# A change to a kernel

A Trainium2 kernel in raw Bass. Each change is traced through the code before it is run; then its result is given, and at the end why.

## The inputs

From the reference program:

~~~python
kernel_name = 'mk_prb_d2_jaxref_r2_f0c7f4'
~~~

The reference program's inputs, by name, type and shape:

~~~text
L0_attn_x: float32 [2, 4096, 512]
L0_attn_w1_w: float32 [512, 512]
L0_attn_w1_b: float32 [512]
L0_attn_v1_w: float32 [512, 512]
L0_attn_v1_b: float32 [512]
L0_attn_w2_w: float32 [512, 512]
L0_attn_w2_b: float32 [512]
L0_attn_conv_w: float32 [512, 1, 3]
L0_attn_A: float32 [512, 16]
L0_attn_B_ssm: float32 [512, 16]
L0_attn_C_ssm: float32 [512, 16]
L0_attn_D_ssm: float32 [512]
L0_ffn_weight: float32 [512, 512]
L0_ffn_bias: float32 [512]
L1_attn_Wq: float32 [512, 512]
L1_attn_bq: float32 [512]
L1_attn_Wk: float32 [512, 512]
L1_attn_bk: float32 [512]
L1_attn_Wv: float32 [512, 512]
L1_attn_bv: float32 [512]
L1_attn_gamma: float32 [512]
L1_attn_beta: float32 [512]
L1_ffn_W_r: float32 [512, 512]
L1_ffn_W_k: float32 [512, 512]
L1_ffn_W_v: float32 [512, 512]
L1_ffn_mu_r: float32 [512]
L1_ffn_mu_k: float32 [512]
~~~

## The kernel

This version passes the check below. Parts that the changes do not touch are left out, as marked.

~~~python
import concourse.bass as bass
from concourse import mybir
P = 128
F32 = mybir.dt.float32
F32R = mybir.dt.float32r
U16 = mybir.dt.uint16
F8 = mybir.dt.float8e4
U32 = mybir.dt.uint32
ALU = mybir.AluOpType
ACT = mybir.ActivationFunctionType
AX = mybir.AxisListType
LN_EPS = 1e-5
QBLOCK = 32
FP6_MAX = 7.5
SCALE_EPS = 1e-30
GRID = 64.0
HEADS = 16
DENOM_EPS = 1e-6
# ... lines 19 to 25 stand in the diff
class Shapes:
    def __init__(self):
        self.B, self.S, self.D = 2, 4096, 512
        self.KT = self.D // P
        self.T = self.B * self.S
        self.NT = self.T // P
        self.GT = 4
        self.GN = self.GT * P
        self.NG = self.T // self.GN
        self.NGB = self.NG // self.B
        self.NTB = self.NT // self.B
        self.NS = 16
        self.NO = self.D // OCTET
        self.NCB = self.S // CHUNK
        self.NCH = self.B * self.NCB
class Stretch:
    begin = {}
    def __init__(self, nc, at, end=SBUF_END):
        self.nc, self.at, self.end = nc, at, end
    def tile(self, name, shape, dt=F32):
        size = 1 if dt == F8 else 4
        for n in shape[1:]:
            size *= n
        step = 256 if size >= 1024 else 32
        at = (self.at + step - 1) // step * step
        self.at = at + size
        assert self.at <= self.end, (name, self.at, self.end)
        self.begin[name] = at
        return self.nc.alloc_sbuf_tensor_at(name, shape, dt, offset=at)
    def split_tile(self, name, shape):
        size = 4
        for n in shape[1:]:
            size *= n
        tile = self.tile(name, [shape[0], 2] + shape[1:], F32R)
        return tile, self.nc.alloc_sbuf_tensor_at(f"{name}_raw", shape, F32, offset=self.at - size)
    def low_tile(self, name, shape):
        tile = self.tile(name, shape, F32R)
        size = 4
        for n in shape[1:]:
            size *= n
        return tile, self.nc.alloc_sbuf_tensor_at(f"{name}_raw", shape, F32, offset=self.at - size)
def load_row(eng, tile, vector):
    return eng.dma_start(tile[:, :], vector.rearrange("(o d) -> o d", o=1).broadcast_to(list(tile.shape)))
def wait_reuse(eng, sem, n, lag, per=1):
# ... lines 70 to 73 left out
def split_products(eng, out, lhs, rhs, first, last, onto=False):
# ... lines 75 to 78 left out
def phase_project(nc, sh, ins, scr, keep, banks, mem):
    KT, D, GT, GN, NG, NGB, NS = sh.KT, sh.D, sh.GT, sh.GN, sh.NG, sh.NGB, sh.NS
    NO, NCB, B = sh.NO, sh.NCB, sh.B
    sb = mem.tile
    RING, TURNED_GROUPS, SQUARE = 6, 2, 32
    def sem(name):
        return nc.alloc_semaphore(name)
# ... lines 86 to 91 left out
    first = [sb(f"b_first{b}", [P, KT, 2, NCB]) for b in range(B)]
# ... lines 93 to 105 left out
    rows = sb("b_rows", [P, 2, GN])
# ... lines 107 to 128 left out
    XB, VB, KB = banks[2:4], banks[4:6], banks[6:8]
    TB = banks[0:2] + banks[6:8]
    ident, mask8, bits = keep["ident"], keep["mask8"], keep["bits"]
    into_t, toep_t, out_pow = keep["into_t"], keep["toep_t"], keep["out_pow"]
# ... lines 133 to 167 left out
        for kt in parts:
# ... lines 169 to 172 left out
    def sync(sp):
        def load_x(g):
            b, q = g // NGB, g % NGB
            tokens = scr["x"][b].rearrange("(u i m) d -> i u m d", u=2, m=CHUNK)
# ... lines 177 to 186 left out
        def store_rows(g):
            sp.wait_ge(rows_set, 2 * (g - 1))
            first = g % (SQUARE // GT) * GT
            for w in range(2):
                for s in range(P // SQUARE):
                    sp.dma_start(scr["rows"][g, w, :, s * SQUARE:(s + 1) * SQUARE],
                                 turned_stats[w][s * SQUARE + first:s * SQUARE + first + GT, :]).then_inc(rows_out, 16)
        def load_rows(g):
# ... lines 195 to 197 left out
            sp.dma_start(rows[:, :, :].rearrange("p w t -> p (w t)"),
                         scr["rows"][g].rearrange("w a i -> (w a i)").rearrange("(o t) -> o t", o=1)
                         .broadcast_to([P, 2 * GN])).then_inc(rows_in, 16)
# ... lines 201 to 207 left out
        tokens = scr["x"][0].rearrange("(u i m) d -> i u m d", u=2, m=CHUNK)
        for t in range(2):
            sp.dma_start(xc[0][:, t, :], tokens[:, t // 2, t % 2, :]).then_inc(x_head[t], 16)
# ... lines 211 to 219 left out
        for g in range(NG):
# ... lines 221 to 234 left out
                        keep["load_first_z"]()
                continue
            if g >= 1:
                store_z(g - 1)
            store_v(g)
            if g == 8:
                sp.wait_ge(k_step, 3)
# ... lines 242 to 248 stand in the diff
                sp.wait_ge(kern_out, 4 * 16)
                k = scr["kern"]
                for c in range(OCTET):
                    one = bass.AP(k.tensor, c * 2 * CHUNK, [[1, CHUNK], [OCTET * 2 * CHUNK, NO], [1, CHUNK]])
                    sp.dma_start(toep_t[c * CHUNK:(c + 1) * CHUNK, :, :], one).then_inc(tab_in, 16)
    def gpsimd(pool):
        def rstd_of(g):
# ... lines 256 to 258 left out
        def power_step(n):
            j, k = (n + 2) // 3, (n + 2) % 3
            if n == 0:
                pool.wait_ge(a_step, 3)
                nc.gpsimd.tensor_scalar(into_t[:, :, :].rearrange("p o s -> p (o s)"), a_cr[:, :], bits[:, 0:1],
                                        bits[:, 4:5], ALU.mult, ALU.add).then_inc(pow_step, 1)
                return
            pool.wait_ge(pow_step, n)
            if k == 0:
                nc.gpsimd.tensor_tensor(a_sq[:, :], a_cr[:, :] if j == 1 else a_sq[:, :],
                                        a_cr[:, :] if j == 1 else a_sq[:, :], ALU.mult).then_inc(pow_step, 1)
            elif k == 1:
                nc.gpsimd.tensor_scalar(a_sel[:, :], a_sq[:, :], bits[:, j:j + 1], bits[:, 4 + j:5 + j],
                                        ALU.mult, ALU.add).then_inc(pow_step, 1)
            else:
                flat = into_t[:, :, :].rearrange("p o s -> p (o s)")
                nc.gpsimd.tensor_tensor(flat, flat, a_sel[:, :], ALU.mult).then_inc(pow_step, 1)
# ... lines 276 to 280 left out
        for kt in range(2):
# ... lines 282 to 291 left out
    def vector(dve):
# ... lines 293 to 320 left out
        def normalise_tokens(g):
            tile = x_stat(g)
            for t in range(GT):
                nc.vector.tensor_scalar(tile[:, t, :], tile[:, t, :], moments[:, t, 0:1], rstd[:, t:t + 1],
                                        ALU.subtract, ALU.mult).then_inc(xn_done, 1)
        def normalise(g):
# ... lines 327 to 330 left out
            for kt in range(KT):
                dve.wait_ge(xn_done, 2 * KT * (g - 1) + kt + 1)
                nc.vector.tensor_tensor(channels(g, kt), channels(g, kt), row(1), ALU.mult).then_inc(xn_done, 1)
# ... lines 334 to 342 left out
        def side_terms(c, kt):
# ... lines 344 to 347 left out
            if q < NGB:
                nc.vector.scalar_tensor_tensor(z[:, kt, ::-1, :], x1_pair(b, q - 1, kt), before, z[:, kt, ::-1, :],
                                               ALU.mult, ALU.add).then_inc(left_done, 1)
                dve.wait_ge(left_done, n)
                nc.vector.scalar_tensor_tensor(z[:, kt, ::-1, :], x1_pair(b, q, kt), behind, z[:, kt, ::-1, :],
                                               ALU.mult, ALU.add).then_inc(right_done, 1)
# ... lines 354 to 356 left out
            nc.vector.scalar_tensor_tensor(z[:, kt, 1, 1:], x1_row(b, 15, kt)[:, 0:NCB - 1], before,
                                           z[:, kt, 1, 1:], ALU.mult, ALU.add).then_inc(left_done, 1)
# ... lines 359 to 361 left out
            nc.vector.scalar_tensor_tensor(z[:, kt, 1, :], x1_row(b, 1, kt), behind, z[:, kt, 1, :],
                                           ALU.mult, ALU.add).then_inc(right_done, 1)
        def state_rates(half):
# ... lines 365 to 375 left out
            nc.vector.tensor_tensor(out_pow[:, :, 0], abc[:, 1, :], abc[:, 2, :], ALU.mult).then_inc(a_step, 1)
        def state_powers(doublings):
            for j in doublings:
                n = 1 << j
                dve.wait_ge(a_step, 6 + 2 * j)
                nc.vector.tensor_tensor(a_cs[:, j + 1, :], a_cs[:, j, :], a_cs[:, j, :], ALU.mult).then_inc(a_step, 1)
# ... lines 382 to 387 left out
            nc.vector.tensor_tensor(out_pow[:, :, CHUNK], out_pow[:, :, 0], a_cs[:, 4, :], ALU.mult).then_inc(a_step, 1)
            nc.vector.tensor_copy(keep["decay"][:, :], a_cs[:, 4, :]).then_inc(a_step, 1)
        def kernel_rows():
            dve.wait_ge(a_step, 16)
            dve.wait_ge(keep["set"], 2)
            for i in range(2):
                dve.wait_ge(k_full, i + 1)
                nc.vector.tensor_copy(kpad[:, i * NO // 2:(i + 1) * NO // 2, CHUNK - 1:2 * CHUNK - 1],
                                      KB[i][0:OCTET, :].rearrange("p (o j) -> p o j", j=CHUNK)).then_inc(k_step, 1)
# ... lines 397 to 429 left out
        for kt in (2, 3):
# ... lines 431 to 433 left out
        for kt in range(KT):
# ... lines 435 to 438 left out
    def scalar(act):
# ... lines 440 to 509 left out
        tokens = scr["x"][0].rearrange("(u i m) d -> i u m d", u=2, m=CHUNK)
        for t in range(2, GT):
            act.dma_start(xc[0][:, t, :], tokens[:, t // 2, t % 2, :]).then_inc(x_head[t], 16)
# ... lines 513 to 520 left out
        for kt in range(KT):
# ... lines 522 to 528 left out
    def tensor(pe):
        def turn_x(g, kt):
# ... lines 531 to 534 left out
            for t in range(GT):
                at = t % 2 * 2 + t // 2
                mm = pe.transpose(TB[kt][:, at * P:(at + 1) * P], x_stat(g)[:, t, kt * P:(kt + 1) * P], ident[:, :])
            mm.then_inc(t_full, 1)
        def body(g):
            x = xt[g % 2]
            for m in range(KT):
                if KT * g + m >= 2:
                    pe.wait_ge(x1_done, KT * g + m - 1)
                for kt in range(KT):
# ... lines 545 to 548 left out
                    mm = split_products(pe, XB[m % 2][:, :], [w1[:, j, kt, m * P:(m + 1) * P] for j in range(2)],
                                        [x[:, j, kt, :] for j in range(2)], kt == 0, kt == KT - 1)
                mm.then_inc(x1_full, 1)
            for m in range(KT):
# ... lines 553 to 556 left out
                for kt in range(KT):
                    if g == 0 and m == 0:
                        pe.wait_ge(w_lo, kt + 1)
                    mm = split_products(pe, VB[m % 2][:, :], [v1[:, j, kt, m * P:(m + 1) * P] for j in range(2)],
                                        [x[:, j, kt, :] for j in range(2)], kt == 0, kt == KT - 1)
                mm.then_inc(v_full, 1)
# ... lines 563 to 565 left out
            if g == 6:
                pe.wait_ge(a_step, 14)
                for i in range(2):
                    pe.matmul(KB[i][0:OCTET, :].rearrange("p (o j) -> p o j", j=CHUNK), mask8[:, :],
                              out_pow[:, i * NO // 2:(i + 1) * NO // 2, 0:CHUNK], start=True, stop=True)\
# ... lines 571 to 574 left out
        pe.wait_ge(vector_set, WARM_SET)
# ... lines 576 to 580 left out
        pe.wait_ge(xn_done, 2)
        multiply_zeros(1)
        pe.wait_ge(const_in, 32)
        for kt in range(KT):
            turn_x(0, kt)
        for g in range(NG):
            body(g)
# ... lines 588 to 594 stand in the diff
    project = keep["project"]
    def sem(name):
# ... lines 597 to 605 stand in the diff
    yo += [areas["late_values"].tile(f"c_y{i}", [P, NCH]) for i in range(Y_FIRST, Y)]
    q_max = first_weight.tile("c_q_max", [P, KT * D // QBLOCK])
    q_scale = first_weight.tile("c_q_scale", [P, KT * D // QBLOCK])
    q_inv = first_weight.tile("c_q_inv", [P, KT * D // QBLOCK])
    gate_one = first_weight.tile("c_gate_one", [P, 1])
    wf_nat = turned_x.tile("c_wf_nat", [P, KT * D])
    q_grid = turned_x.tile("c_q_grid", [P, KT * D], F8)
    w2, wf, wk, wv = late["w2"], late["wf"], late["wk"], late["wv"]
    w2_raw, wk_raw = late["w2_raw"], late["wk_raw"]
    z_in = [sem(f"c_z_in{i}") for i in range(Z // 2)]
    y_stored = [sem(f"c_y_stored{i}") for i in range(Y // 2)]
# ... lines 617 to 623 stand in the diff
    HI = 2 * KT
    q_step, f_turned, f_hi = sem("c_q_step"), sem("c_f_turned"), sem("c_f_hi")
    FB, YB, SB = banks[2:4], banks[4:6], (banks[6:8], banks[0:2])
    into_t, toep_t, out_pow, mask8 = keep["into_t"], keep["toep_t"], keep["out_pow"], keep["mask8"]
    ident = keep["ident"]
    z_of = scr["z"].rearrange("(o c) r n -> o (c r) n", c=OCTET)
    y_of = scr["y"].rearrange("(o c) m n -> o (c m) n", c=OCTET)
    mask4 = keep["mask4"]
    TURN_AT, WEIGHTS_AT, QUANTISE_AT = {24: 0, 26: 1, 28: 2, 30: 3}, 32, 7
# ... lines 633 to 642 stand in the diff
        "weights": (w_lo, 4 * KT), "y_taken": y_done,
    }
    def load_z(o):
        nc.sync.dma_start(zo[o % Z][:, :], z_of[o]).then_inc(z_in[o // 2 % (Z // 2)], 16)
    def load_first_z():
        nc.sync.wait_ge(*project["split"])
        nc.sync.wait_ge(*project["x1"])
        nc.sync.wait_ge(*project["z_head"])
        for h in range(2):
            nc.sync.wait_ge(*project["z_front"][h])
# ... lines 653 to 672 stand in the diff
    def sync(sp):
        project["store_last_v"]()
        sp.wait_ge(*project["v_taken"])
        for o in range(Z_FIRST, NO):
            if o == NO // KT:
# ... lines 678 to 684 stand in the diff
            if o == NO - 4:
                mix["load_front"]()
            if o in MIX_STORE_AT:
                mix["store_scales"](MIX_STORE_AT[o])
            if o in MIX_LOAD_AT:
# ... lines 690 to 713 stand in the diff
                mix["clear_sums"]()
            if o == MIX_BANKS_AT:
                mix["join_biases"]()
            if o in MIX_SCALE_AT:
                mix["scale_q"](MIX_SCALE_AT[o])
        mix["scale_q"](MIX_SCALE_LAST)
# ... lines 720 to 730 stand in the diff
            nc.vector.tensor_tensor(tile[:, 1, kt, :], raw[:, kt, :], tile[:, 0, kt, :].bitcast(F32),
                                    ALU.subtract).then_inc(w_lo, 1)
        NB, NC = KT * D // QBLOCK // 2, KT * D // 2
        def wide(tile, of_half):
            return tile[:, of_half].unsqueeze(2).broadcast_to([P, NB, QBLOCK])
        def quantise_step(i):
            k, part = QUANTISE_STEPS[i]
# ... lines 738 to 740 left out
            if part is not None:
                half, of_half = slice(part * NC, (part + 1) * NC), slice(part * NB, (part + 1) * NB)
                nat, grid = wf_nat[:, half], q_grid[:, half]
                blocks = nat.rearrange("p (b e) -> p b e", e=QBLOCK)
            if k == 0:
                ins_ = nc.vector.tensor_reduce(q_max[:, of_half], blocks, AX.X, ALU.max, apply_absolute_value=True)
            elif k == 1:
                ins_ = nc.vector.tensor_scalar(q_scale[:, :], q_max[:, :], GRID / FP6_MAX, GRID * SCALE_EPS, ALU.mult,
                                               ALU.max)
            elif k == 2:
                ins_ = nc.vector.reciprocal(q_inv[:, :], q_scale[:, :])
            elif k == 3:
                ins_ = nc.vector.tensor_tensor(grid.rearrange("p (b e) -> p b e", e=QBLOCK), blocks,
                                               wide(q_inv, of_half), ALU.mult, saturate=False)
            else:
# ... lines 756 to 762 stand in the diff
        for o in range(NO):
            if o + 1 < NO:
# ... lines 765 to 777 stand in the diff
            if o in MIX_PREPARE_AT:
                mix["prepare_step"](*MIX_PREPARE_AT[o])
            if o in MIX_LOW_AT:
                mix["low_q"](MIX_LOW_AT[o])
            if o == MIX_HEAD_AT:
# ... lines 783 to 789 stand in the diff
        def store(o):
            act.wait_ge(y_done, o + 1)
            act.dma_start(y_of[o], yo[o % Y][:, :]).then_inc(y_stored[o // 2 % (Y // 2)], 16)
        def weight_high(i, kt, tile, raw):
            if kt == 0:
                act.wait_ge(raw_in[i], 16 * KT)
            nc.scalar.activation(tile[:, 0, kt, :], raw[:, kt, :], ACT.Copy).then_inc(w_hi, 1)
        act.wait_ge(*project["x1"])
        act.wait_ge(*project["powers"])
        nc.scalar.activation(gate_one[:, :], keep["neg_half"][:, 0:1], ACT.Sigmoid)
        pieces = [(w2_raw, "L0_attn_w2_w", raw_in[0]), (wk_raw, "L1_attn_Wk", raw_in[1])]
        for o in range(NO):
# ... lines 802 to 806 left out
            if o == WEIGHT_PIECES_AT:
                for h in range(2):
                    act.wait_ge(*project["z"][h])
                    act.wait_ge(*project["v"][h])
                act.wait_ge(*project["powers"])
# ... lines 812 to 821 left out
            if WEIGHTS_AT <= o < WEIGHTS_AT + 2 * KT:
                i, kt = divmod(o - WEIGHTS_AT, KT)
                weight_high(i, kt, *((w2, w2_raw), (wk, wk_raw))[i])
            store(o)
            if MIX_IN_AT <= o < MIX_IN_AT + 3:
                mix["normalise_input"](o - MIX_IN_AT)
            if o == MIX_BANKS_AT + 6:
                mix["set_sums"](0)
                mix["set_keys"](0)
            if o == MIX_HEAD_AT:
                mix["high_front"](0)
            if o in MIX_HIGH_AT:
                mix["high_q"](MIX_HIGH_AT[o])
            if o == NO - 3:
                mix["normalise_input"](3)
            if o >= NO - 2:
# ... lines 838 to 852 stand in the diff
        def turn_weight(kt):
            if kt == 0:
                pe.wait_ge(q_step, len(QUANTISE_STEPS))
            if kt >= 2:
                pe.wait_ge(w_lo, KT + kt - 1)
            for ot in range(KT):
                mm = pe.transpose(FB[kt % 2][:, ot * P:(ot + 1) * P], wf_nat[:, pairs_of(ot, kt)],
                                  ident[:, :])
            mm.then_inc(f_turned, 1)
        pe.wait_ge(*project["v_taken"])
        for p in range(NO // 2):
# ... lines 864 to 871 stand in the diff
                    mix["open_banks"]()
    return sync, gpsimd, vector, scalar, tensor
def phase_mix(nc, sh, ins, scr, keep, banks, areas, late):
    KT, D, NT, NTB, B, NCB, NCH = sh.KT, sh.D, sh.NT, sh.NTB, sh.B, sh.NCB, sh.NCH
    sp, pool, dve, act, pe = nc.sync, nc.gpsimd, nc.vector, nc.scalar, nc.tensor
    tables, second_weight, front, rest = [areas[n].tile for n in ("tables", "second_weight", "tokens", "rest")]
    NBL = D // QBLOCK
    Q, PREP, SQUARE = 4, 4, 32
    HD = D // HEADS
    HP = P // HD
    def sem(name):
        return nc.alloc_semaphore(name)
    w2, wf, wk, wv = late["w2"], late["wf"], late["wk"], late["wv"]
    nat = [tables(f"d_nat{i}", [P, 2, D], F32R) for i in range(Q)]
    kh = [tables(f"d_kh{i}", [P, 2, D], F32R) for i in range(2)]
    kr = [tables(f"d_kr{i}", [P, D]) for i in range(2)]
# ... lines 888 to 941 left out
    BA, BB, BX, BK = banks[0:4]
    BG = banks[4:8]
# ... lines 944 to 971 left out
    def load_x(N):
# ... lines 973 to 976 left out
        rows = scr["x"][b].rearrange("(h i m) d -> h i m d", h=2, m=CHUNK)
        sp.dma_start(xs[N % Q][:, :], rows[h, :, m, :]).then_inc(x_ld[N % Q], 16)
# ... lines 979 to 992 left out
    def store_scales(N):
        sp.wait_ge(square_done, N + 1)
        rows = scr["scales"]
        by_block = bass.AP(rows.tensor, N * SQUARE * P, [[SQUARE, P // SQUARE], [P, SQUARE], [1, SQUARE]])
        sp.dma_start(by_block, square[:, :]).then_inc(scales_out, 16)
    def load_scales(N):
# ... lines 999 to 1003 left out
        rows = scr["scales"]
        spread = bass.AP(rows.tensor, N * SQUARE * P, [[2 * P, NBL // 2], [0, 2 * P // NBL], [1, 2 * P]])
        sp.dma_start(scale_rows[:, N % 2, :, :].rearrange("p k t -> p (k t)"), spread).then_inc(scales_in, 16)
    def turn_q(N):
# ... lines 1008 to 1020 left out
        for N in range(NT + 1):
# ... lines 1022 to 1054 left out
    def clear_sums():
        pool.wait_ge(*keep["project"]["sides"])
# ... lines 1057 to 1062 left out
    def gpsimd(pool):
# ... lines 1064 to 1074 left out
        def root(N):
# ... lines 1076 to 1079 left out
            nc.gpsimd.tensor_scalar(keep["shift1"][:, N:N + 1], keep["rstd1"][:, N:N + 1], moments[N % 2][:, 0:1],
                                    -1.0, ALU.mult, ALU.mult).then_inc(norm_done, 1)
        for parts in FRONT, BEHIND:
            low_u(0, parts)
        pool.wait_ge(sums_set, 1 + B)
# ... lines 1085 to 1093 left out
        for N in range(FILL + 1, NT):
# ... lines 1095 to 1119 left out
    def normalise_input(N):
        act.wait_ge(x_ld[N % Q], N // Q * 16 + 32)
        act.wait_ge(vector_set, SHIFT_SET)
# ... lines 1123 to 1130 left out
        elif N in (1, 2):
# ... lines 1132 to 1194 left out
        for N in range(FILL, NT):
# ... lines 1196 to 1228 left out
        for kt in range(KT):
            layer["plain_high"](kt)
        for kt in range(KT):
            layer["weight_high"](1, kt)
        take_products(B - 1)
    def gate(pair, parts=slice(0, KT)):
# ... lines 1235 to 1238 left out
        nc.vector.tensor_tensor(u_raw[pair % 2][:, parts, :], u_raw[pair % 2][:, parts, :],
                                v_raw[pair % 2][:, parts, :], ALU.mult).then_inc(gated, 1)
# ... lines 1241 to 1245 left out
    def shift_input():
        nc.vector.memset(q_scale[:, NBL:SQUARE], 0.0).then_inc(vector_set, 1)
        nc.vector.scalar_tensor_tensor(shift0[:, :], keep["mean0"][:, :], -1.0, keep["rstd0"][:, :],
                                       ALU.mult, ALU.mult).then_inc(vector_set, 1)
    def prepare_step(N, k):
        tile = xq[N % 3]
        blocks = tile[:, :].rearrange("p (b e) -> p b e", e=QBLOCK)
# ... lines 1253 to 1261 left out
        elif k == 2:
            if N == 0:
                dve.wait_ge(vector_set, SHIFT_SET)
# ... lines 1265 to 1275 left out
    def vector(dve):
# ... lines 1277 to 1308 left out
        def sums_column(b):
            dve.wait_ge(ks_full, b + 1)
            dve.wait_ge(keep["set"], 3)
            for j in range(HP):
                rows = slice(j * HD, (j + 1) * HD)
# ... lines 1314 to 1318 left out
        def values(b):
            dve.wait_ge(kv_full, b + 1)
            dve.wait_ge(ks_done, b + 1)
            for j in range(HP):
                rows = slice(j * HD, (j + 1) * HD)
                for t in range(KT):
                    own = slice(t * P + j * HD, t * P + (j + 1) * HD)
                    nc.vector.scalar_tensor_tensor(keep["kv"][rows, b, t, j * HD:(j + 1) * HD],
                                                   keep["bv_row"][rows, own], ksum[rows, t:t + 1], BA[rows, own],
                                                   ALU.mult, ALU.add).then_inc(kv_done, 1)
# ... lines 1329 to 1345 left out
        for N in range(FILL, NT):
# ... lines 1347 to 1378 left out
        for kt in range(KT):
            layer["plain_low"](kt)
        sums_column(B - 1)
        for kt in range(KT):
            layer["weight_low"](1, kt)
        values(B - 1)
    def turn_in(dst, src, s):
        for kt in range(KT):
            mm = pe.transpose(dst[:, kt * P:(kt + 1) * P], src[:, kt * P:(kt + 1) * P], ident[:, :])
        mm.then_inc(s, 1)
    def open_bank(bank):
        pe.matmul(bank[:, :], w2[:, 0, 0, 0:P], w2[:, 0, 0, :], start=True, stop=True).then_inc(bank_open, 1)
    def open_banks():
        pe.wait_ge(*keep["scan"]["weights"])
        for bank in (BX, BK):
            open_bank(bank)
    mix = {
        "steps": PREP, "tiles_ahead": Q, "load_x": load_x, "load_front": load_front, "clear_sums": clear_sums,
# ... lines 1397 to 1402 left out
    def tensor(pe):
        def parts(tile, kt):
            return [tile[:, j, kt, :] for j in range(2)]
        def outer(M):
# ... lines 1407 to 1415 left out
            for c in range(KT):
                cols = slice(c * P, (c + 1) * P)
                for i, j in ((0, 0), (0, 1), (1, 0)):
                    mm = pe.matmul(BG[c][:, :], s[:, i, cols], r[:, j, :], start=M % NTB == 0 and i == j,
                                   stop=M % NTB == NTB - 1 and i == 1, skip_group_check=True)
            mm.then_inc(outer_done, 1)
        def sums_column(b):
            pe.wait_ge(kacc_done, (b + 1) * NTB)
            for t in range(KT):
                mm = pe.matmul(BA[:, t:t + 1], kacc[b][:, t * P:(t + 1) * P], ones[:, :], start=True, stop=True)
            mm.then_inc(ks_full, 1)
        def values(b):
# ... lines 1428 to 1430 left out
            for t in range(KT):
                cols = slice(t * P, (t + 1) * P)
                for c in range(KT):
                    mm = pe.matmul(BA[:, cols], gt[:, c, cols], wv[:, c, cols], start=(c == 0), stop=(c == KT - 1))
            mm.then_inc(kv_full, 1)
        def forward(N, last):
            pe.wait_ge(x2_set, N + 1)
            pe.wait_ge(q_lo, N + 1)
            for kt in range(KT):
                mm = split_products(pe, sum_bank(N)[:, :], parts(qt[N % 2], kt), parts(wf, kt), False,
                                    last and kt == KT - 1, True)
            return mm
        def scanned(N, channels=range(KT), last=False):
            u, cols = ut[N // 2 % 2], slice(N % 2 * P, (N % 2 + 1) * P)
            for kt in channels:
                mm = split_products(pe, sum_bank(N)[:, :], [u[:, j, kt, cols] for j in range(2)], parts(w2, kt), False,
# ... lines 1447 to 1453 left out
        def keys(M):
            pe.wait_ge(n_lo, M + 1)
            pe.wait_ge(k_set, M + 1)
            for kt in range(KT):
                mm = split_products(pe, keys_bank(M)[:, :], parts(nt[M % 2], kt), parts(wk, kt), False, kt == KT - 1,
                                    True)
            mm.then_inc(k_full, 1)
# ... lines 1461 to 1477 left out
        for N in range(FILL, NT):
# ... lines 1479 to 1509 left out
def phase_second_layer(nc, sh, ins, scr, keep, banks, areas, ahead):
    sp, pool, dve, act, pe = nc.sync, nc.gpsimd, nc.vector, nc.scalar, nc.tensor
    front = keep["mix"]
    KT, D, GT, GN, NG, NGB, NCB, B = sh.KT, sh.D, sh.GT, sh.GN, sh.NG, sh.NGB, sh.NCB, sh.B
    HD = D // HEADS
    HP = P // HD
    KVC = P + HP
    small = areas["tables"].tile
    def over(tile, name, shape, dt=F32, skip=0):
        return nc.alloc_sbuf_tensor_at(name, shape, dt, offset=Stretch.begin[tile] + skip)
    def sem(name):
        return nc.alloc_semaphore(name)
# ... lines 1522 to 1572 left out
    KQB, RVB, CB = [banks[i] for i in (2, 1, 3, 0)], banks[4:6], banks[6:8]
# ... lines 1574 to 1579 left out
    def load_turned(g):
        h, b, q = g % 2, g // NGB, g % NGB
        columns = scr["xnt"].rearrange("(k p) t -> p k t", p=P)
# ... lines 1583 to 1587 left out
        sp.dma_start(xt[h][:, :, NCB:], columns[:, :, g * GN:(g + 1) * GN]).then_inc(xt_ld[h], 16)
        if q:
            sp.dma_start(xt[h][:, :, 0:NCB], columns[:, :, g * GN - NCB:g * GN]).then_inc(xt_ld[h], 16)
        else:
            end = (b + 1) * NGB * GN
            sp.dma_start(xt[h][:, :, 1:NCB], columns[:, :, end - NCB:end - 1]).then_inc(xt_ld[h], 16)
    def sync(sp):
# ... lines 1595 to 1608 left out
        for g in range(NG):
# ... lines 1610 to 1614 left out
            rows = scr["out"][b].rearrange("(h i m) d -> i m h d", h=2, m=CHUNK)
            if g < NG - 1:
                sp.wait_ge(out_done, GT * (g + 1))
                for j in range(2):
                    sp.dma_start(rows[:, 2 * q + j, :, :], x2[h][:, 2 * j:2 * j + 2, :]).then_inc(o_st[h], 16)
            else:
                for t in range(GT):
                    sp.wait_ge(out_done, GT * g + t + 1)
                    sp.dma_start(rows[:, 2 * q + t // 2, t % 2, :], x2[h][:, t, :]).then_inc(o_st[h], 16)
# ... lines 1624 to 1669 left out
    def prev_term(g, m, kt, rest):
# ... lines 1671 to 1674 left out
        if n == 0:
            act.wait_ge(vector_set, RESTS_SET)
# ... lines 1677 to 1753 left out
    def mix_sum(g, m, kt, mu):
        n, at = g * 8 + 4 * m + kt, g * 12 + 8 * m + kt
# ... lines 1756 to 1759 left out
        nc.vector.scalar_tensor_tensor(mixed[kt % 2][:, :], current(g % 2, kt), mu[:, kt:kt + 1],
                                       prev[kt % 2][:, :], ALU.mult, ALU.add).then_inc(mix_done, 1)
# ... lines 1762 to 1771 left out
    def set_rests():
        for tile, mu in ((rest_k, mu_k), (rest_r, mu_r)):
            nc.vector.tensor_scalar(tile[:, :], mu, -1.0, 1.0, ALU.mult, ALU.add).then_inc(vector_set, 1)
    def vector(dve):
        def mix(g, slot, m, kt, mu):
# ... lines 1777 to 1821 left out
        def gated(g, t):
# ... lines 1823 to 1827 left out
            nc.vector.tensor_tensor(ff[t % 2][:, :], RVB[t % 2][:, :], gate[:, t, :], ALU.mult).then_inc(ff_done, 1)
        def attention(g, t):
# ... lines 1830 to 1843 left out
            for c in range(2):
                sums = CB[c][:, 0:2 * KVC].rearrange("p (a x) -> p a x", a=2)[:, :, 0:P]
                nc.vector.tensor_tensor(
                    att[t % 2][:, c * 2 * P:(c + 1) * 2 * P].rearrange("p (a j d) -> p a j d", a=2, j=HP),
                    sums.rearrange("p a (j d) -> p a j d", j=HP),
                    rden[:, c, :, :].unsqueeze(3).broadcast_to([P, 2, HP, HD]), ALU.mult).then_inc(c_done, 1)
        def tile_stats(g, t):
# ... lines 1851 to 1860 left out
            nc.vector.scalar_tensor_tensor(y[t][:, :], y[t][:, :], moments[t % 2][:, 0:1], gamma[:, :],
                                           ALU.subtract, ALU.mult).then_inc(scaled, 1)
        def tile_out(g, h, t):
# ... lines 1864 to 1867 left out
            nc.vector.scalar_tensor_tensor(x2[h][:, t, :], y[t][:, :], rstd[t][:, :], x2[h][:, t, :],
                                           ALU.mult, ALU.add).then_inc(out_done, 1)
# ... lines 1870 to 1872 left out
    def channels_out(g, j, slot, w, done, m):
# ... lines 1874 to 1879 left out
        for kt in range(KT):
# ... lines 1881 to 1884 left out
            mm = split_products(pe, KQB[m][:, :], [w[i][:, kt, m * P:(m + 1) * P] for i in range(2)],
                                [ring[slot][:, i, kt, :] for i in range(2)], kt == 0, kt == KT - 1)
        mm.then_inc(done, 1)
# ... lines 1888 to 1895 left out
    def tensor(pe):
        def tokens_out(t, left, w, parts=None):
            for kt in range(KT):
                if parts is not None:
                    pe.wait_ge(lo_done, parts + kt + 1)
                mm = split_products(pe, RVB[t % 2][:, :], [left[:, i, kt, t * P:(t + 1) * P] for i in range(2)],
                                    [w[i][:, kt, :] for i in range(2)], kt == 0, kt == KT - 1)
            return mm
        def attention(g, t):
# ... lines 1905 to 1907 left out
            for a in range(KT):
                mm = pe.matmul(CB[a // 2][:, a % 2 * KVC:(a % 2 + 1) * KVC], qt[:, a, t * P:(t + 1) * P],
                               keep["kv"][:, b, a, :], start=True, stop=True)
            mm.then_inc(c_full, 1)
# ... lines 1912 to 1977 left out
def two_layer_kernel(nc, ins, out):
    sh = Shapes()
    KT, D, T, NT, NS, NO, B = sh.KT, sh.D, sh.T, sh.NT, sh.NS, sh.NO, sh.B
# ... lines 1981 to 2008 left out
    keep["into_t"] = mem.tile("into_t", [P, NO, NS])
    keep["toep_t"] = mem.tile("toep_t", [P, NO, CHUNK])
    keep["out_pow"] = mem.tile("out_pow", [P, NO, CHUNK + 1])
# ... lines 2012 to 2023 left out
    banks = [nc.alloc_psum_tensor(f"bank{i}", [P, 512], F32) for i in range(8)]
    weight = 4 * KT * D
# ... lines 2026 to 2029 left out
    under = Stretch(nc, SBUF_END - 9 * weight, SBUF_END - 2 * weight)
# ... lines 2031 to 2034 left out
    late["wv_in"] = nc.alloc_semaphore("late_wv_in")
    places = [after_tables, after_tables + 2 * weight, after_tables + 4 * weight, after_tables + 6 * weight,
              after_tables + 8 * weight]
    late_at = SBUF_END - 9 * weight
    project = phase_project(nc, sh, ins, scr, keep, banks, Stretch(nc, after_tables))
    mix_areas = {
        "tables": Stretch(nc, after_ident, places[1]),
        "second_weight": Stretch(nc, places[1], places[2]),
        "tokens": Stretch(nc, places[2], places[4]),
        "rest": Stretch(nc, places[4], late_at),
    }
    mix, mix_ahead = phase_mix(nc, sh, ins, scr, keep, banks, mix_areas, late)
# ... lines 2047 to 2052 stand in the diff
    }, late, mix_ahead)
    layer = phase_second_layer(nc, sh, ins, scr, keep, banks, mix_areas, ahead)
    run_phases(nc, "two_layers", (project, scan, mix, layer))
def kernel(**inputs):
    import numpy as np
    import concourse.bacc as bacc
    from concourse.bass_utils import run_bass_kernel_spmd
    nc = bacc.Bacc("TRN2", target_bir_lowering=False, num_devices=1)
    arrays, ins = {}, {}
    raw = {name: np.ascontiguousarray(inputs[name]) for name in INPUTS}
    KT, OCT, NS = 4, 64, 16
# ... lines 2064 to 2070 stand in the diff
        turned = raw[name].T
        if name == "L0_attn_v1_w":
            turned = turned[:, paired]
        if name == "L0_attn_w2_w":
            turned = turned[paired]
        laid[name] = turned.reshape(KT, P, 512).transpose(1, 0, 2)
    laid["cols"] = np.concatenate([per_partition(raw[n][paired] if n == "L0_attn_v1_b" else raw[n]) for n in COLUMNS]
                                  + [per_partition(raw["L0_attn_conv_w"])], axis=1)
    laid["x_turned"] = raw["L0_attn_x"].reshape(2, 256, 8, 2, KT, P).transpose(0, 2, 5, 4, 3, 1).reshape(16, P, KT, 512)
    rows = raw["L0_attn_A"].reshape(OCT, OCTET, NS).transpose(1, 0, 2)
    laid["a_rows"] = np.repeat(rows[:, None], CHUNK, axis=1).reshape(P, OCT * NS)
    laid["abc"] = np.stack([by_state(raw[n]) for n in ("L0_attn_A", "L0_attn_B_ssm", "L0_attn_C_ssm")], axis=1)
    laid["d_rows"] = by_state(raw["L0_attn_D_ssm"])
    consts = np.zeros((P, P + 20), np.float32)
    p = np.arange(P)
# ... lines 2086 to 2092 left out
    for name, a in laid.items():
        a = np.ascontiguousarray(a)
        arrays[f"in_{name}"] = a
        ins[name] = nc.dram_tensor(f"in_{name}", a.shape, mybir.dt.from_np(a.dtype), kind="ExternalInput").ap()
# ... lines 2097 to 2100 left out
~~~

## The check

Each version is built for the chip and then run in the instruction-level simulator with its race detector on. The run must end, and the outputs must be finite and agree with the reference within bounds. A version can fail by a data race, a semaphore race, a deadlock, NaN or inf, wrong values, a read of memory that it has not written, or a refusal by the build. The simulator fills memory that was never written with NaN and refuses most reads of bytes that still belong to an earlier tile. The race detector takes semaphore waits and drains, with what follows from them, as order. Queue order serves between TensorE's matmuls and transposes, except in the row-tile case below; on another engine it does not order a compute instruction's write after an earlier compute instruction's read, whatever the distance. It also counts as data races, when nothing orders them, two engines on one PSUM bank and 32-partition quadrant, reads included; two matmuls from different row tiles of one tiling mode into one bank and quadrant; and two Pool instructions in which different Q7 cores both read or both write the same 16 partitions, the cores being counted from each operand's start partition. A wait on an engine's compute instruction covers its earlier compute instructions. Most reads of SBUF or PSUM bytes last written under another tensor's name are refused, padding included.

## Change 1, to the kernel above

~~~diff
--- before.py
+++ after.py
@@ -19,7 +19,7 @@
 SBUF_AT, SBUF_END = 16640, 229120
 CHUNK = 16
 OCTET = 8
-WARM_SET, STATES_SET, SHIFT_SET, RESTS_SET = 1, 3, 5, 7
+WARM_SET, STATES_SET, SHIFT_SET, RESTS_SET = 1, 5, 7, 9
 TURNED = ["L0_attn_w1_w", "L0_attn_v1_w", "L0_attn_w2_w", "L1_attn_Wk", "L1_attn_Wv",
           "L1_ffn_W_k", "L1_attn_Wq", "L1_ffn_W_r", "L1_ffn_W_v"]
 COLUMNS = ["L0_attn_w1_b", "L0_attn_v1_b", "L1_attn_bq", "L1_ffn_mu_r", "L1_ffn_mu_k"]
@@ -242,7 +242,7 @@
                 k = scr["kern"]
                 for h in range(2):
                     for i in range(2):
-                        to = bass.AP(k.tensor, (h * OCTET + i * OCTET // 2) * 2 * CHUNK,
+                        to = bass.AP(k.tensor, ((h ^ i) * OCTET + i * OCTET // 2) * 2 * CHUNK,
                                      [[2 * CHUNK, OCTET // 2], [2 * OCTET * 2 * CHUNK, NO // 2], [1, 2 * CHUNK]])
                         sp.dma_start(to, kpad[h * OCTET // 2:(h + 1) * OCTET // 2, i:NO:2, :]).then_inc(kern_out, 16)
             if g == 9:
@@ -588,7 +588,7 @@
     return sync, gpsimd, vector, scalar, tensor
 def phase_scan(nc, sh, ins, scr, keep, banks, areas, late, mix):
     KT, D, NO, NCB, NCH, NS, B = sh.KT, sh.D, sh.NO, sh.NCB, sh.NCH, sh.NS, sh.B
-    Z, Z_FIRST, Y, Y_FIRST, TABS = 10, 6, 8, 4, 6
+    Z, Z_FIRST, Y, Y_FIRST, TABS, STATES = 10, 6, 8, 4, 6, 4
     HALF = P // 2
     EIGHTHS = OCTET // 2
     turned_x, first_weight, tokens = [areas[n] for n in ("turned_x", "first_weight", "tokens")]
@@ -597,9 +597,10 @@
         return nc.alloc_semaphore(name)
     zo = [tokens.tile(f"c_z{i}", [P, NCH]) for i in range(3)]
     state = [tokens.tile(f"c_state{i}", [P, B, NCB]) for i in range(2)]
+    state += [areas["late_weights"].tile(f"c_state{i}", [P, B, NCB]) for i in range(2, STATES)]
     into = [tokens.tile(f"c_into{i}", [P, EIGHTHS, NS]) for i in range(TABS)]
     toep = [tokens.tile(f"c_toep{i}", [P, EIGHTHS, CHUNK]) for i in range(TABS)]
-    outof = [tokens.tile(f"c_outof{i}", [P, OCTET, CHUNK]) for i in range(TABS)]
+    outof = [tokens.tile(f"c_outof{i}", [P, EIGHTHS, CHUNK]) for i in range(TABS)]
     zo += [first_weight.tile(f"c_z{i}", [P, NCH]) for i in range(3, Z_FIRST)]
     zo += [areas["second_half"].tile(f"c_z{i}", [P, NCH]) for i in range(Z_FIRST, Z)]
     yo = [first_weight.tile(f"c_y{i}", [P, NCH]) for i in range(Y_FIRST)]
@@ -617,7 +618,7 @@
     vector_set = keep["vector_set"]
     tab_done = sem("c_tab_done")
     own_full, state_done = sem("c_own_full"), sem("c_state_done")
-    y_full, y_done = sem("c_y_full"), sem("c_y_done")
+    y_full, y_done, toep_done = sem("c_y_full"), sem("c_y_done"), sem("c_toep_done")
     raw_in = [sem(f"c_raw_in{i}") for i in range(2)]
     wf_in = sem("c_wf_in")
     w_hi, w_lo = keep["w_hi"], keep["w_lo"]
@@ -633,10 +634,10 @@
     QUANTISE_STEPS = [(k, part) for k in range(5) for part in ((0, 1), (None,))[k in (1, 2)]]
     QUANTISED_AT, WEIGHT_PIECES_AT, BIASES_AT = 1, 6, 30
     MIX_IN_AT, MIX_BANKS_AT, MIX_HEAD_AT, MIX_X_AT = 38, 42, 61, 38
-    MIX_PREPARE_AT = {first + k: (N, k) for N, first in ((0, 41), (1, 45), (2, 51)) for k in range(mix["steps"])}
-    MIX_STORE_AT, MIX_LOAD_AT, MIX_TURN_AT = {53: 0, 57: 1, 63: 2}, {56: 0, 60: 1}, {54: 0, 59: 1}
-    MIX_SCALE_AT, MIX_SCALE_LAST = {53: 0, 59: 1}, 2
-    MIX_HIGH_AT, MIX_LOW_AT = {53: 0, 60: 1}, {54: 0, 61: 1}
+    MIX_PREPARE_AT = {first + k: (N, k) for N, first in ((0, 43), (1, 49), (2, 56)) for k in range(mix["steps"])}
+    MIX_STORE_AT, MIX_LOAD_AT, MIX_TURN_AT = {55: 0, 61: 1}, {58: 0}, {56: 0}
+    MIX_SCALE_AT, MIX_SCALE_LAST = {57: 0, 62: 1}, 2
+    MIX_HIGH_AT, MIX_LOW_AT = {55: 0, 60: 1}, {57: 0, 62: 1}
     keep["scan"] = {
         "y": [(y_stored[i], 32 * NO // Y) for i in range(Y // 2)],
         "y_front": [(y_stored[i], 32 * NO * (KT - 1) // KT // Y) for i in range(Y // 2)],
@@ -653,20 +654,21 @@
         for o in range(Z_FIRST):
             load_z(o)
     keep["load_first_z"] = load_first_z
-    def quarters(bank, tables, p, stop):
-        for i, k in ((0, 0), (1, 1), (0, 1), (1, 0)):
-            o, rows = 2 * p + k, slice(i * HALF, (i + 1) * HALF)
-            yield nc.tensor.matmul(bank[i][k * HALF:(k + 1) * HALF, :],
-                                   tables[o % TABS][rows, :, :].rearrange("p e s -> p (e s)"), zo[o % Z][rows, :],
-                                   start=True, stop=stop, skip_group_check=not stop)
+    QUARTERS = ((0, 0), (1, 0), (0, 1), (1, 1))
+    def half(i):
+        return slice(i * HALF, (i + 1) * HALF)
+    def from_z(out, tables, p, i, k, stop):
+        o = 2 * p + k
+        return nc.tensor.matmul(out, tables[o % TABS][half(i), :, :].rearrange("p e s -> p (e s)"),
+                                zo[o % Z][half(i), :], start=True, stop=stop, skip_group_check=not stop)
     def own(p):
         pe = nc.tensor
         pe.wait_ge(z_in[p % (Z // 2)], 32 * (2 * p // Z + 1))
         pe.wait_ge(tab_done, 3 * (2 * p + 2))
         if p >= 2:
             pe.wait_ge(state_done, B * (2 * p - 2))
-        for mm in quarters(SB[p % 2], into, p, True):
-            mm.then_inc(own_full, 1)
+        for i, k in QUARTERS:
+            from_z(SB[p % 2][i][half(i ^ k), :], into, p, i, k, True).then_inc(own_full, 1)
     def start_scan():
         own(0)
     keep["start_scan"] = start_scan
@@ -678,7 +680,7 @@
                 for h in range(2):
                     sp.wait_ge(*project["z"][h])
             if o >= Z:
-                sp.wait_ge(y_full, (o - Z) // 2 * 2 + 1)
+                sp.wait_ge(y_full, 4 * ((o - Z) // 2 + 1))
             load_z(o)
             if MIX_X_AT <= o < MIX_X_AT + mix["tiles_ahead"]:
                 mix["load_x"](o - MIX_X_AT)
@@ -690,24 +692,24 @@
                 mix["load_scales"](MIX_LOAD_AT[o])
             if o in MIX_TURN_AT:
                 mix["turn_q"](MIX_TURN_AT[o])
+        mix["load_scales"](1)
+        mix["turn_q"](1)
+        mix["store_scales"](2)
         mix["load_scales"](2)
         mix["turn_q"](2)
     def gpsimd(pool):
         pool.wait_ge(*project["split"])
         pool.wait_ge(*project["powers"])
         pool.wait_ge(keep["tables_in"], 64 + 16 * OCTET)
-        blocks = mask8.unsqueeze(2).broadcast_to([P, OCTET, CHUNK])
         half_blocks = mask4.unsqueeze(2).broadcast_to([P, EIGHTHS, CHUNK])
         for o in range(NO):
             i = o % TABS
             if o >= TABS:
-                pool.wait_ge(y_full, o - TABS + 1)
-            for tile, rows in ((into[i], into_t[:, o, :]), (toep[i], toep_t[:, o, :])):
+                pool.wait_ge(y_full, 4 * ((o - TABS) // 2 + 1))
+            for tile, rows in ((into[i], into_t[:, o, :]), (toep[i], toep_t[:, o, :]),
+                               (outof[i], out_pow[:, o, 1:CHUNK + 1])):
                 nc.gpsimd.tensor_tensor(tile[:, :, :], rows.unsqueeze(1).broadcast_to([P, EIGHTHS, CHUNK]), half_blocks,
                                         ALU.mult).then_inc(tab_done, 1)
-            nc.gpsimd.tensor_tensor(outof[i][:, :, :],
-                                    out_pow[:, o, 1:CHUNK + 1].unsqueeze(1).broadcast_to([P, OCTET, CHUNK]), blocks,
-                                    ALU.mult).then_inc(tab_done, 1)
             if o == TABS:
                 nc.gpsimd.memset(keep["kv"][:, :, :, :], 0.0).then_inc(keep["set"], 1)
             if o == 28:
@@ -720,11 +722,11 @@
     def vector(dve):
         def scan(o):
             dve.wait_ge(own_full, 4 * (o // 2 + 1))
-            if o >= 2:
-                dve.wait_ge(y_full, o - 1)
+            if o >= STATES:
+                dve.wait_ge(y_full, 4 * ((o - STATES) // 2 + 1))
             rate = keep["decay"][:, o:o + 1].broadcast_to([P, NCB - 1])
             for b in range(B):
-                nc.vector.tensor_tensor_scan(state[o % 2][:, b, 1:], rate, SB[o // 2 % 2][o % 2][:, b * NCB:(b + 1) * NCB - 1],
+                nc.vector.tensor_tensor_scan(state[o % STATES][:, b, 1:], rate, SB[o // 2 % 2][o % 2][:, b * NCB:(b + 1) * NCB - 1],
                                              0.0, ALU.mult, ALU.add).then_inc(state_done, 1)
         def weight_low(i, kt, tile, raw):
             dve.wait_ge(w_hi, HI + KT * i + kt + 1)
@@ -756,7 +758,8 @@
                 ins_ = nc.vector.tensor_tensor(blocks, grid.rearrange("p (b e) -> p b e", e=QBLOCK),
                                                wide(q_scale, of_half), ALU.mult)
             ins_.then_inc(q_step, 1)
-        for i in range(2):
+        dve.wait_ge(*project["powers"])
+        for i in range(STATES):
             nc.vector.memset(state[i][:, :, 0:1], 0.0).then_inc(vector_set, 1)
         dve.wait_ge(vector_set, STATES_SET)
         scan(0)
@@ -765,13 +768,13 @@
                 scan(o + 1)
             if QUANTISE_AT <= o < QUANTISE_AT + len(QUANTISE_STEPS):
                 quantise_step(o - QUANTISE_AT)
-            if o - 2 in TURN_AT:
-                kt = TURN_AT[o - 2]
+            if o - 4 in TURN_AT:
+                kt = TURN_AT[o - 4]
                 dve.wait_ge(f_hi, kt + 1)
                 nc.vector.tensor_tensor(wf[:, 1, kt, :], FB[kt % 2][:, :], wf[:, 0, kt, :].bitcast(F32), ALU.subtract)\
                   .then_inc(w_lo, 1)
-            if WEIGHTS_AT < o <= WEIGHTS_AT + 2 * KT:
-                i, kt = divmod(o - 1 - WEIGHTS_AT, KT)
+            if WEIGHTS_AT + 3 <= o < WEIGHTS_AT + 3 + 2 * KT:
+                i, kt = divmod(o - 3 - WEIGHTS_AT, KT)
                 weight_low(i, kt, *((w2, w2_raw), (wk, wk_raw))[i])
             if o == MIX_IN_AT:
                 mix["shift"]()
@@ -783,7 +786,7 @@
                 mix["gate_front"](0)
     def scalar(act):
         def take(o):
-            act.wait_ge(y_full, o + 1)
+            act.wait_ge(y_full, 4 * (o // 2 + 1))
             if o >= Y:
                 act.wait_ge(y_stored[o // 2 % (Y // 2)], 32 * (o // Y))
             nc.scalar.activation(yo[o % Y][:, :], YB[o % 2][:, :], ACT.Copy).then_inc(y_done, 1)
@@ -838,15 +841,22 @@
                 mix["set_sums"](o - NO + 3)
     def tensor(pe):
         def within(p):
-            if p:
-                pe.wait_ge(y_done, 2 * p)
-            for mm in quarters(YB, toep, p, False):
-                pass
-        def out_of(t):
-            pe.wait_ge(state_done, B * (t + 1))
-            pe.matmul(YB[t % 2][:, :], outof[t % TABS][:, :, :].rearrange("p c m -> p (c m)"),
-                      state[t % 2][:, :, :].rearrange("p b n -> p (b n)"), start=False, stop=True,
-                      skip_group_check=True).then_inc(y_full, 1)
+            for k in (1, 0):
+                for i in range(2):
+                    if p and k:
+                        pe.wait_ge(y_done, 2 * p - 1 + i)
+                    mm = from_z(YB[i][half(k), :], toep, p, i, k, False)
+                    if k:
+                        mm.then_inc(toep_done, 1)
+        def out_of(p):
+            pe.wait_ge(state_done, B * (2 * p + 2))
+            for r, k in ((0, 0), (1, 0), (0, 1), (1, 1)):
+                if k:
+                    pe.wait_ge(toep_done, 2 * (p + 1))
+                o = 2 * p + (r ^ k)
+                pe.matmul(YB[r ^ k][half(k), :], outof[o % TABS][half(r), :, :].rearrange("p c m -> p (c m)"),
+                          state[o % STATES][half(r), :, :].rearrange("p b n -> p (b n)"), start=False, stop=True,
+                          skip_group_check=True).then_inc(y_full, 1)
         def pairs_of(ot, kt):
             first = ot * D + kt // 2 * 2 * P + kt % 2
             return slice(first, first + 2 * P - 1, 2)
@@ -864,8 +874,8 @@
             if p + 1 < NO // 2:
                 own(p + 1)
             within(p)
+            out_of(p)
             for o in (2 * p, 2 * p + 1):
-                out_of(o)
                 if o in TURN_AT:
                     turn_weight(TURN_AT[o])
                 if o == MIX_BANKS_AT:
@@ -2047,6 +2057,7 @@
     scan = phase_scan(nc, sh, ins, scr, keep, banks, {
         "first_weight": Stretch(nc, places[0], places[1]),
         "late_values": Stretch(nc, SBUF_END - 3 * weight, SBUF_END - 2 * weight),
+        "late_weights": Stretch(nc, SBUF_END - 2 * weight, SBUF_END - weight),
         "second_half": Stretch(nc, places[1] + weight, places[2]),
         "tokens": Stretch(nc, places[2], places[3]),
         "turned_x": Stretch(nc, places[3], places[4]),
@@ -2064,7 +2075,9 @@
     def per_partition(a):
         return a.reshape(KT, P, -1).transpose(1, 0, 2).reshape(P, -1)
     def by_state(a):
-        return a.reshape(OCT // 2, 2, 2, OCTET // 2, -1).transpose(1, 3, 4, 0, 2).reshape(-1, OCT)
+        octets = a.reshape(OCT // 2, 2, 2, OCTET // 2, -1)
+        halves = np.stack([octets[:, :, 0], octets[:, ::-1, 1]], axis=2)
+        return halves.transpose(1, 3, 4, 0, 2).reshape(-1, OCT)
     paired = np.arange(512).reshape(OCT // 2, 2, 2, OCTET // 2).transpose(0, 2, 1, 3).reshape(-1)
     laid = {name: a for name, a in raw.items() if name not in PACKED}
     for name in TURNED:
~~~

### Trace

1. Hunks in order.
- `STATES_SET, SHIFT_SET, RESTS_SET` rise by 2.
- The kernel-row store uses `(h ^ i)` in its DRAM offset.
- `STATES = 4`. `c_state2` and `c_state3` go into a new area, and `outof` shrinks to `EIGHTHS`.
- Semaphore `toep_done` is added.
- The tables that place mix steps move.
- `quarters` becomes `from_z`. `own` writes `SB[..][i][half(i ^ k)]`.
- Waits on `y_full` count four per pair. Three loads and stores follow the sync loop.
- Pool builds `outof` with `mask4`.
- `scan` uses four states. DVE waits for `powers`, then does four memsets. The low parts of the weights move later.
- `take`, `within` and `out_of` change.
- `late_weights` spans `SBUF_END - 2 * weight` to `SBUF_END - weight`. `by_state` swaps halves.

2. Does the layout stay consistent? Write a channel as (pair, u, v, e). A z tile o=2p+k has u=k, and its row half i has v=i. `own` puts it in bank i, half h=i^k, so u=h^i. New `by_state` has column v=0 holding u=h and column v=1 holding `octets[:, ::-1, 1]`, so u=1-h. That is u=h^v, and bank i is scanned with decay column i. The two agree, and the stacked shape (32,2,2,4,n) transposes as before.

3. Kernel rows: `mask8` reduces states to row 4h+e, and column `i:NO:2` has v=i. The true octet is 2p+(h^i), which is exactly the new offset. `toep_t` reads c=4v+e at octet 2p+u. `d_rows` uses the same `by_state`, so it follows. `a_rows` is in z layout and feeds only `into_t`, which z rows use.

4. Output: `within` writes bank i=v, half k=u. `out_of` takes o=2p+(r^k), state half r. That half holds u=r^(r^k)=k and goes to bank r^k, half k. Values land where the toeplitz part landed. `outof` now has 4x16=64 columns for a 64-partition output. `mask4` depends on e in z rows (c,m), and state rows (h,e,s) have the same (p//16)%4 pattern because NS=CHUNK=16.

5. Do different row tiles meet in one bank and quadrant? In `own`, row tile i always writes bank i. In `within`, the same holds. In `out_of`, k=0: r=0 writes bank 0 low and r=1 writes bank 1 low, both the same row tiles as `within`. For k=1, r=0 writes bank 1 high and r=1 writes bank 0 high, crossing `within`. `pe.wait_ge(toep_done, 2 * (p + 1))` stands before them; `within(p)` gives exactly two increments, on its k=1 matmuls. At p=0 it waits for 2, at p=31 for 64. Closed.

6. Across pairs, `within(p)`, k=1, i=0 writes bank 0 high after row tile 1 did in `out_of(p-1)`. It waits for `y_done` 2p-1, so `take(2p-2)` has finished, and that waited for `y_full` 4p. For i=1 it waits for 2p. The k=0 matmuls follow both waits. Closed, readers included.

7. Accumulation flags: the Trainium skill's PSUM page says a first matmul clears the bank in the quadrants it writes. Each `within` quarter owns two quadrants of one bank, and its `out_of` with `start=False` adds after it. No group clears another.

8. Counts. `y_full` gains 4 per pair. z slot at o=10 waits for 4, at o=63 for 108 (pair 26). Pool at o=6 waits for 4. `scan(4)` waits for 4, which covers state 0's reads by `out_of(0)`. `scan(63)` waits for 120 (pair 29). Every wait is a multiple of 4, so no partial value is taken.

9. Is there a deadlock? `out_of(p)` needs `state_done` 4p+4, that is `scan(2p+1)` at DVE trip 2p. That scan needs `own(p)` and `out_of(p-2)`. `own(p+1)` needs `state_done` 4p, scans to 2p-1. Tables for o=2p+3 need pair p-2. No cycle at p=0, 14 or 31.

10. Turns: PE at o=28 waits for `w_lo` 5, given at DVE trip 28 after `scan(29)`, whose `own(14)` is issued earlier. At o=30 the same holds with trip 30. The FB lows are at trips 28,30,32,34 and the weight lows at 35 to 42. `open_banks` at PE o=42 needs 16, reached at DVE trip 42, which needs `own(21)` for `scan(43)`. Closed.

11. Mix steps: `prepare_step` runs at 43-46, 49-52 and 56-59. Sync stores scales 0 at trip 55, where `load_z(55)` needs pair 22. Pool's `scale_q(0)` at 57 would need sync trip 58, which needs pair 24. `scale_q(1)` at Pool 62 would need the load after the sync loop, reached after `load_z(63)` with pair 26. Pool has then built tables to 62, enough for pair 30, so sync is not held by it. ACT at 60 has already taken y 60, so nothing sync needs is behind it. Bodies of these steps are left out, but the printed slots form no cycle.

12. `vector_set`: 1 warm plus 4 memsets is 5, two in `shift_input` make 7, two in `set_rests` make 9. Closed.

13. Who owns `late_weights`? Two state tiles take 2 x 2048 bytes of 8192. `under` ends at `SBUF_END - 2 * weight`, and `late_values` ends there too, so neither overlaps. Column 0 is memset and columns 1 on are scanned, per b, so reads are all written under the tile's own name. The earlier project tenants and later second-layer tenants are in left-out lines. DVE waits for `project["powers"]` before the memsets, which orders it after the power tables. No printed access conflicts.

14. Legality: 64-row operands starting at partition 0 or 64 and outputs at 0 or 64 match tile positions. Pool reads and writes only SBUF.

15. Forecast: layout, row tiles and counts hold. The riskiest new accesses are the crossed `out_of` matmuls, closed by the `toep_done` wait; the residual doubt is the tenancy of `late_weights`. A pass is expected.

Verdict before the run: it passes the check (chance of passing: 75 in 100).

### Result

The version passed the check.

## Why change 1 passed

A near version failed with a data race:

~~~text
PsumBankConflict: PSUM bank conflict (core 0): PE WRITE(bank4) and the earlier PE WRITE(bank4) both use PSUM bank 4, partitions 64-95, and nothing orders them: the earlier instruction is PE instruction #1590 and engine PE is only synchronized with PE instructions through #1584. PSUM collision: two Tensor Engine matmuls from different row tiles (stationary operands at SBUF partitions 0 and 64, tiling mode 64x64) write the same PSUM bank quadrant (partitions 64-127 and 64-127) without ordering. The PE array runs different row tiles of one tiling mode concurrently; on trn2 this is NRT error 1004 (PSUM_COLLISION) at 4 or more fp32 columns per matmul and silently wrong sums at 1-2 columns.
[cut]
~~~

From that version to this one (the hunks that bear on the fault; 3 others are left out):

~~~diff
--- before.py
+++ after.py
@@ -619,5 +619,5 @@
     tab_done = sem("c_tab_done")
     own_full, state_done = sem("c_own_full"), sem("c_state_done")
-    y_full, y_done = sem("c_y_full"), sem("c_y_done")
+    y_full, y_done, toep_done = sem("c_y_full"), sem("c_y_done"), sem("c_toep_done")
     raw_in = [sem(f"c_raw_in{i}") for i in range(2)]
     wf_in = sem("c_wf_in")
@@ -842,12 +842,16 @@
     def tensor(pe):
         def within(p):
-            for i in range(2):
-                if p:
-                    pe.wait_ge(y_done, 2 * p - 1 + i)
-                for k in range(2):
-                    from_z(YB[i][half(k ^ i), :], toep, p, i, k ^ i, False)
+            for k in (1, 0):
+                for i in range(2):
+                    if p and k:
+                        pe.wait_ge(y_done, 2 * p - 1 + i)
+                    mm = from_z(YB[i][half(k), :], toep, p, i, k, False)
+                    if k:
+                        mm.then_inc(toep_done, 1)
         def out_of(p):
             pe.wait_ge(state_done, B * (2 * p + 2))
-            for r, k in ((0, 0), (1, 1), (0, 1), (1, 0)):
+            for r, k in ((0, 0), (1, 0), (0, 1), (1, 1)):
+                if k:
+                    pe.wait_ge(toep_done, 2 * (p + 1))
                 o = 2 * p + (r ^ k)
                 pe.matmul(YB[r ^ k][half(k), :], outof[o % TABS][half(r), :, :].rearrange("p c m -> p (c m)"),
~~~

The weakest place is the high half of the two `YB` banks. `within(p)` writes bank i from row tile i only. The k=1 products of `out_of(p)` cross over: r=1 writes `YB[0][half(1), :]` from partitions 64 up, after row tile 0 wrote there. The PSUM page forbids two row tiles on one bank and quadrant at once, and the check's queue order does not serve there. `pe.wait_ge(toep_done, 2 * (p + 1))` closes it: each `within` adds two increments, on its k=1 matmuls.

The near version had no such semaphore. Its `out_of` order `(0, 0), (1, 1), (0, 1), (1, 0)` put r=1, k=1 second, onto bank 4 high, where `within` with i=0, k=1 had written. The message names that case: bank 4 (`YB[0]`), partitions 64-95, stationary operands at partitions 0 and 64, mode 64x64. The pair of matmuls is likely these two. The `state_done` wait did not help, since the scans it counts follow `own`, not `within`.

Back across pairs, `pe.wait_ge(y_done, 2 * p - 1 + i)` serves: `take(2p-2)` waited for `y_full` 4p, so the crossed matmul has ended.

On a chip. No chip run of this version is shown, and a pass in the simulator leaves that open.

The trace in hindsight. The forecast was right. Step 5 decided it: it found the crossed row tiles in `out_of` and the `toep_done` wait, with 2 at p=0 and 64 at p=31. Step 6 closed the way back. One remark in step 11 is false, without effect on its conclusion: with Pool held at trip 62, the tables built are not enough for pair 30 to finish, because `own(31)` stands before `within(30)` on PE and waits for `tab_done` 192, which needs table 63. Pairs through 29 finish, and sync needs only pair 26. Recounted: `y_full` 4, 108 and 120; `w_lo` 5 and 16; `vector_set` 5, 7, 9; two state tiles of 2048 bytes. Steps 3 and 4 rested partly on the unprinted contents of `mask8` and `mask4` and the unprinted uses of `d_rows`, step 11 on unprinted mix bodies, and step 13 on unprinted earlier and later tenants of `late_weights`. The pass settles those for the simulator.

To carry over. When 64-row matmuls are reordered or split so that accumulation crosses halves, list for each PSUM bank and quadrant which row tile writes it in turn, and require a semaphore wait or an explicit drain wherever the row tile changes within one tiling mode.
